# A change to a kernel

A Trainium2 kernel in Tile for eight cores. Each change is traced through the code before it is run; then its result is given, and at the end why.

## The inputs

From the reference program:

~~~python
kernel_name = 'mk_vit_tower_postln_d1_tok_img512_r4_fbab72'
~~~

The reference program's inputs, by name, type and shape, before any split over the cores:

~~~text
x: bfloat16 [64, 84, 84, 3]
L0_tok_conv_w: bfloat16 [16, 16, 15, 128]
L0_tok_conv_b: bfloat16 [128]
L0_tok_gamma: bfloat16 [128]
L0_tok_beta: bfloat16 [128]
L0_tok_dense_w: bfloat16 [128, 128]
L0_tok_dense_b: bfloat16 [128]
L0_attn_K1_w: bfloat16 [128, 128]
L0_attn_K1_b: bfloat16 [128]
L0_attn_Q1_w: bfloat16 [128, 128]
L0_attn_K2_w: bfloat16 [128, 128]
L0_attn_K2_b: bfloat16 [128]
L0_attn_Q2_w: bfloat16 [128, 128]
L0_attn_V_w: bfloat16 [128, 128]
L0_attn_lambda_q1: bfloat16 [8, 1]
L0_attn_lambda_k1: bfloat16 [8, 1]
L0_attn_lambda_q2: bfloat16 [8, 1]
L0_attn_lambda_k2: bfloat16 [8, 1]
L0_attn_gn_w: bfloat16 [128]
L0_attn_gn_b: bfloat16 [128]
L0_attn_out_w: bfloat16 [128, 128]
L0_attn_out_b: bfloat16 [128]
L0_ffn_gfc1_w: bfloat16 [128, 128]
L0_ffn_gfc1_b: bfloat16 [128]
L0_ffn_gfc2_w: bfloat16 [8, 128]
L0_ffn_gfc2_b: bfloat16 [8]
L0_ffn_W1: bfloat16 [512, 128]
L0_ffn_b1: bfloat16 [512]
L0_ffn_W2: bfloat16 [128, 512]
L0_ffn_b2: bfloat16 [128]
L0_ffn_ln_g: bfloat16 [128]
L0_ffn_ln_b: bfloat16 [128]
L0_ffn_tv_W1: bfloat16 [8, 512, 128]
L0_ffn_tv_b1: bfloat16 [8, 512]
L0_ffn_tv_W2: bfloat16 [8, 128, 512]
L0_ffn_tv_b2: bfloat16 [8, 128]
L0_ffn_tv_ln_g: bfloat16 [8, 128]
L0_ffn_tv_ln_b: bfloat16 [8, 128]
~~~

## The kernel

This version passes the check below. Lines that stand in the diff are not repeated here, as marked.

~~~python
import concourse.bass as bass
from concourse import mybir
from concourse.libnrt import PhysicalAddress
from concourse.replica_groups import logical_to_physical_core_id
from concourse.kernels.custom_comms.operand import get_peer_info
BF = mybir.dt.bfloat16
F32 = mybir.dt.float32
ACT = mybir.ActivationFunctionType
ALU = mybir.AluOpType
AX = mybir.AxisListType
def input_shard_spec():
    c8 = ("core_a", "core_b", "hbm")
    return {"x": (c8, None, None, None), "L0_ffn_tv_W1": (c8, None, None), "L0_ffn_tv_W2": (c8, None, None)}
def _t(h):
    return h[tuple(slice(None) for _ in h.shape)]
def _d(h, offset, dims):
    return bass.AP(_t(h).tensor, offset, [list(d) for d in dims])
def kernel(tc, ins, outs):
    nc = tc.nc
    I = lambda n: ins[n]
    out = outs[0]
    with tc.sbuf_pool(name="sb", bufs=1) as sb, tc.psum_pool(name="ps", bufs=1) as ps:
        ncnt = [0]
        def S(shape, dt, name):
            return sb.tile(shape, dt, name=name)
        def PB(bank, shape, dt, name):
            ncnt[0] += 1
            return ps.tile(shape, dt, name=f"{name}_{ncnt[0]}", offset=2048 * bank)
        nc.scalar.preload_act_table_set("natural_log_exp_and_others")
        xt = S([40, 5 + 18 * 252], BF, "xt")
        nc.vector.memset(xt[0:8, 0:257], 0.0)
        onesq = S([128, 512], BF, "onesq")
        nc.vector.memset(onesq[:], 1.0)
        wc = S([128, 2, 5, 384], BF, "wc")
        nc.sync.dma_start(out=xt[8:40, 2:4541], in_=_d(I("x"), 15 * 252 - 3, [[4032, 4], [21168, 8], [1, 4539]]))
        nc.sync.dma_start(out=xt[0:8, 257:4541], in_=_d(I("x"), 0, [[21168, 8], [1, 4284]]))
        for h in range(2):
            nc.sync.dma_start(
                out=wc[:, h, :, :],
                in_=_d(I("L0_tok_conv_w"), h * 128 * 1920, [[1920, 128], [1, 1920]]),
            )
        xq = S([40, 2, 18, 54], BF, "xq")
        xqc = S([40, 3 * 972 + 64], BF, "xqc")
        nc.vector.memset(xqc[:, 2916:2980], 0.0)
        wrm = PB(7, [128, 512], F32, "wrm")
        for i in range(8):
            nc.tensor.matmul(wrm[:], onesq[:, 0:128], onesq[:], start=True, stop=True)
        ident = S([128, 128], BF, "ident")
        nc.gpsimd.memset(ident[:], 1.0)
        nc.gpsimd.affine_select(out=ident[:], in_=ident[:], compare_op=ALU.is_equal, fill=0.0, base=0,
                                pattern=[[-1, 128]], channel_multiplier=1)
        PBASE = 56
        pm = S([128, 336], BF, "pm")
        nc.vector.memset(pm[:], 0.0)
        nc.vector.tensor_copy(
            pm[:, PBASE:PBASE + 144].rearrange("p (a b) -> p a b", a=8)[:, :, 0:16],
            ident[:].rearrange("p (a b) -> p a b", a=8),
        )
        vec = S([8, 128], BF, "vec")
        for i, n in enumerate(["L0_tok_dense_b", "L0_attn_out_b", "L0_tok_conv_b", "L0_tok_gamma", "L0_tok_beta",
                               "L0_attn_gn_w", "L0_attn_gn_b", "L0_ffn_gfc1_b"]):
            nc.gpsimd.dma_start(out=vec[i:i + 1, :], in_=_d(I(n), 0, [[128, 1], [1, 128]]))
        wn = S([128, 8, 128], BF, "wn")
        wnames = ["L0_attn_Q1_w", "L0_attn_Q2_w", "L0_attn_K1_w", "L0_attn_K2_w", "L0_attn_V_w", "L0_attn_out_w", "L0_ffn_gfc1_w"]
        dw = S([128, 128], BF, "dw")
        nc.sync.dma_start(out=dw[:], in_=_t(I("L0_tok_dense_w")))
        for i, n in enumerate(wnames):
            nc.sync.dma_start(out=wn[:, i, :], in_=_t(I(n)))
        nc.sync.dma_start(out=wn[0:8, 7, :], in_=_t(I("L0_ffn_gfc2_w")))
        w1n = S([128, 2, 4, 128], BF, "w1n")
        w2n = S([128, 2, 512], BF, "w2n")
        nc.sync.dma_start(out=w1n[:, 0, :, :], in_=_d(I("L0_ffn_tv_W1"), 0, [[512, 128], [1, 512]]))
        nc.sync.dma_start(out=w2n[:, 0, :], in_=_d(I("L0_ffn_tv_W2"), 0, [[512, 128], [1, 512]]))
        nc.sync.dma_start(out=w1n[:, 1, :, :], in_=_d(I("L0_ffn_W1"), 0, [[512, 128], [1, 512]]))
# ... lines 75 to 84 stand in the diff
        tvb1 = S([8, 512], BF, "tvb1")
        tvb2 = S([9, 128], BF, "tvb2")
        b1r = S([1, 512], BF, "b1r")
# ... lines 88 to 94 stand in the diff
        nc.sync.dma_start(out=b1r[:], in_=_d(I("L0_ffn_b1"), 0, [[512, 1], [1, 512]]))
        nc.sync.dma_start(out=tvb2[0:8, :], in_=_t(I("L0_ffn_tv_b2")))
# ... lines 97 to 107 stand in the diff
        nc.gpsimd.memset(qt[:], 0.0)
# ... lines 109 to 125 stand in the diff
            nc.gpsimd.memset(gmat[32 * g:32 * g + 32, 32 * g:32 * g + 32], 1.0 / 800.0)
# ... lines 127 to 132 stand in the diff
            if j == 0:
                nc.vector.memset(xq[:, 0, :, 0:3], 0.0)
        for j in (3, 4, 2):
            d_ = xqc[:, (j - 2) * 972:(j - 1) * 972].rearrange("p (c r x) -> p c r x", c=3, r=18)
            s_ = bass.AP(xt[:].tensor, 2 + 48 * j, [[xb, 40], [1, 3], [252, 18], [3, 18]])
            if j == 2:
                nc.vector.tensor_copy(d_, s_)
            else:
                nc.scalar.activation(d_, s_, ACT.Copy)
        xk = S([126, 3, 3, 200], BF, "xk")
        xkf = xk[:].rearrange("p g c t -> p (g c) t")
        xp = PB(0, [128, 2, 1024], BF, "xp")
        GR = [7, 7, 4]
        def xtr(j, t):
            g, c = divmod(t, 3)
            n = GR[g]
            m = 18 * n
            if j < 2:
                src = bass.AP(xq[:].tensor, j * 972 + g * 378 + c, [[xq[:].ap[0][0], 40], [3, m]])
            else:
                m = 128
                src = xqc[:, (j - 2) * 972 + c * 324 + g * 126:(j - 2) * 972 + c * 324 + g * 126 + 128]
            bk, tt = (0, t) if t < 5 else (1, t - 5)
            nc.tensor.transpose(xp[0:m, bk, tt * 200 + j * 40:tt * 200 + j * 40 + 40], src, ident[0:40, 0:40])
        we = S([128, 3, 384], BF, "we")
        SH = [(0, 0), (0, -1), (0, 1), (-1, 0), (1, 0)]
        fp = [PB(4 + g, [128, 384], F32, "fp") for g in range(3)]
        M = [128, 128, 72]
        folds = [(hf, g, i) for hf, g in [(0, 0), (0, 1), (1, 1), (1, 2)] for i in range(5)]
        def fold(hf, g, i):
            a, b = SH[i]
            off = PBASE + (7 * g - 8 * hf - 1 - a) * 18 - 1 - b
            nc.tensor.matmul(fp[g][0:M[g], :], pm[:, off:off + M[g]],
                             bass.AP(wc[:].tensor, hf * 1920 + i * 384, [[wc[:].ap[0][0], 128], [1, 384]]),
                             start=(i == 0 and (hf == 0 or g == 2)), stop=(i == 4 and (hf == 1 or g == 0)))
        for j in (0, 1, 3, 2, 4):
            for t in range(9):
                xtr(j, t)
        for f in folds:
            fold(*f)
        nc.vector.tensor_copy(xkf[:, 0:5, :], xp[0:126, 0, 0:1000].rearrange("p (t c) -> p t c", t=5))
        nc.scalar.activation(xkf[:, 5:6, :], xp[0:126, 1, 0:200].rearrange("p (t c) -> p t c", t=1), ACT.Copy)
        nc.scalar.activation(we[:, 0, :], fp[0][:], ACT.Copy)
        nc.scalar.activation(xkf[0:72, 6:9, :], xp[0:72, 1, 200:800].rearrange("p (t c) -> p t c", t=3), ACT.Copy)
# ... lines 177 to 225 stand in the diff
            K = [126, 126, 72][g]
            nc.tensor.matmul(yp[:], we[0:K, g, c * 128:c * 128 + 128], xk[0:K, g, c, :], start=(t == 0), stop=(t == 8))
# ... lines 228 to 235 stand in the diff
        nc.scalar.activation(sq[:], yc[:], ACT.Square)
        vp = PB(5, [128, 200], F32, "vp")
        nc.tensor.matmul(vp[:], onesq[:, 0:128], sq[:], start=True, stop=True)
        rs1 = S([128, 200], F32, "rs1")
        nc.scalar.activation(rs1[:], vp[:], ACT.Ln, bias=epst[:, 0:1], scale=1.0 / 128.0)
# ... lines 241 to 249 stand in the diff
        for u, dst in enumerate([wown, wbase]):
            tpw = PB(u, [128, 8, 128], BF, "tw")
            for ft in range(4):
                nc.tensor.transpose(tpw[:, ft, :], w1n[:, u, ft, :], ident[:])
                nc.tensor.transpose(tpw[:, 4 + ft, :], w2n[:, u, :].rearrange("p (f t) -> p t f", t=4)[:, ft, :], ident[:])
            if u == 0:
                nc.vector.tensor_copy(dst[:], tpw[:])
            else:
                nc.scalar.activation(dst[:, 0:4], tpw[:, 0:4], ACT.Copy)
                nc.scalar.activation(dst[:, 4:8], tpw[:, 4:8], ACT.Copy)
        with tc.collective(replica_groups=[list(range(8))], shared_outs=[wall[:]], sems=1) as cc:
            (recv,) = cc.sems
# ... lines 262 to 481 stand in the diff
~~~

## The check

Each version is built for the chip and then run in the instruction-level simulator with its race detector on. The run must end, and the outputs must be finite and agree with the reference within bounds. A version can fail by a data race, a semaphore race, a deadlock, NaN or inf, wrong values, a read of memory that it has not written, or a refusal by the build. The simulator fills memory that was never written with NaN and refuses most reads of bytes that still belong to an earlier tile. Tile gives a tile its slot at its first write; tiles of one tag take their slots in the order in which the code first writes them, while other ready work may be reordered; a deadlock over slots is found when the kernel is built.

## Change 1, to the kernel above

~~~diff
--- before.py
+++ after.py
@@ -75,10 +75,9 @@
         nc.sync.dma_start(out=w2n[:, 1, :], in_=_t(I("L0_ffn_W2")))
         cen = S([128, 128], BF, "cen")
         nc.gpsimd.tensor_scalar_add(cen[:], ident[:], -1.0 / 128.0)
-        kbrow = S([1, 2, 8, 2, 16], BF, "kbrow")
-        nc.gpsimd.memset(kbrow[:], 0.0)
+        kbrow = S([1, 8, 2, 16], BF, "kbrow")
         for m, n in enumerate(["L0_attn_K1_b", "L0_attn_K2_b"]):
-            nc.gpsimd.dma_start(out=kbrow[:, m, :, m, :], in_=_d(I(n), 0, [[128, 1], [16, 8], [1, 16]]))
+            nc.gpsimd.dma_start(out=kbrow[:, :, m, :], in_=_d(I(n), 0, [[128, 1], [16, 8], [1, 16]]))
         lamr = S([1, 4, 8], BF, "lamr")
         for i, n in enumerate(["L0_attn_lambda_q1", "L0_attn_lambda_q2", "L0_attn_lambda_k1", "L0_attn_lambda_k2"]):
             nc.gpsimd.dma_start(out=lamr[:, i, :], in_=_d(I(n), 0, [[8, 1], [1, 8]]))
@@ -88,7 +87,6 @@
         gb2c = S([8, 1], BF, "gb2c")
         gb2r = S([1, 8], BF, "gb2r")
         lnt = S([9, 2, 128], BF, "lnt")
-        lnr = S([1, 2, 128], BF, "lnr")
         nc.gpsimd.dma_start(out=gb2r[:], in_=_d(I("L0_ffn_gfc2_b"), 0, [[8, 1], [1, 8]]))
         nc.gpsimd.dma_start(out=gb2c[:], in_=_d(I("L0_ffn_gfc2_b"), 0, [[1, 8], [1, 1]]))
         nc.sync.dma_start(out=tvb1[:], in_=_t(I("L0_ffn_tv_b1")))
@@ -97,11 +95,12 @@
         nc.sync.dma_start(out=tvb2[8:9, :], in_=_d(I("L0_ffn_b2"), 0, [[128, 1], [1, 128]]))
         for i, (a, b) in enumerate([("L0_ffn_tv_ln_g", "L0_ffn_ln_g"), ("L0_ffn_tv_ln_b", "L0_ffn_ln_b")]):
             nc.sync.dma_start(out=lnt[0:8, i, :], in_=_t(I(a)))
-            nc.sync.dma_start(out=lnr[:, i, :], in_=_d(I(b), 0, [[128, 1], [1, 128]]))
             nc.sync.dma_start(out=lnt[8:9, i, :], in_=_d(I(b), 0, [[128, 1], [1, 128]]))
-        wq = S([128, 8, 2, 16], BF, "wq")
-        wk = S([128, 2, 8, 2, 16], BF, "wk")
-        nc.gpsimd.memset(wk[:], 0.0)
+        mrow = S([1, 2, 8, 2, 8], BF, "mrow")
+        nc.gpsimd.memset(mrow[:], 0.0)
+        mv_ = mrow[:].rearrange("p m a b c -> p m (a b c)").rearrange("p m (a t d) -> p m a t d", a=4, t=2)
+        for m in range(2):
+            nc.gpsimd.memset(mv_[:, m, :, m, :], 1.0)
         zt = S([128, 8, 32], BF, "zt")
         nc.gpsimd.memset(zt[:], 0.0)
         qt = S([128, 2, 8, 32], BF, "qt")
@@ -109,17 +108,13 @@
         kbd = S([128, 2, 8, 2, 25], BF, "kbd")
         vbd = S([128, 8, 2, 4, 16], BF, "vbd")
         nc.gpsimd.memset(vbd[:], 0.0)
-        at = [S([128, 2, 4, 32], BF, f"at{T}") for T in range(2)]
+        at = [S([128, 2, 2, 4, 32], BF, f"at{T}") for T in range(2)]
         for T in range(2):
             nc.gpsimd.memset(at[T][:], 0.0)
-        gx = S([9, 2, 25, 4], BF, "gx")
-        nc.gpsimd.memset(gx[:], 1.0)
-        coef = S([9, 100], BF, "coef")
-        nc.gpsimd.memset(coef[:], 1.0)
-        nc.gpsimd.affine_select(out=coef[:], in_=coef[:], compare_op=ALU.is_ge, fill=-8.0, base=7,
-                                pattern=[[0, 100]], channel_multiplier=-1)
-        onef = S([1, 128], F32, "onef")
-        nc.gpsimd.memset(onef[:], 1.0)
+        hones = S([128, 64], BF, "hones")
+        nc.gpsimd.memset(hones[:], 0.0)
+        for a in range(4):
+            nc.gpsimd.memset(hones[32 * a:32 * a + 32, 16 * a:16 * a + 16], 1.0)
         gmat = S([128, 128], F32, "gmat")
         nc.gpsimd.memset(gmat[:], 0.0)
         for g in range(4):
@@ -127,6 +122,16 @@
         epst = S([128, 2], F32, "epst")
         nc.vector.memset(epst[:, 0:1], 1e-3)
         nc.vector.memset(epst[:, 1:2], 1e-5)
+        gx = S([9, 2, 25, 4], BF, "gx")
+        nc.gpsimd.memset(gx[:], 1.0)
+        coef = S([9, 100], F32, "coef")
+        nc.gpsimd.memset(coef[:], 0.03)
+        nc.gpsimd.affine_select(out=coef[:], in_=coef[:], compare_op=ALU.is_ge, fill=1.0 - 8 * 0.03, base=7,
+                                pattern=[[0, 100]], channel_multiplier=-1)
+        lnf = S([9, 2, 128], F32, "lnf")
+        nc.gpsimd.tensor_copy(lnf[:], lnt[:])
+        onef = S([1, 128], F32, "onef")
+        nc.gpsimd.memset(onef[:], 1.0)
         xb = xt[:].ap[0][0]
         for j in range(2):
             nc.vector.tensor_copy(xq[:, j], bass.AP(xt[:].tensor, 2 + 48 * j, [[xb, 40], [252, 18], [1, 54]]))
@@ -177,49 +182,81 @@
         nc.vector.tensor_copy(we[:, 1, :], fp[1][:])
         nc.scalar.activation(we[0:72, 2, :], fp[2][0:72, :], ACT.Copy)
         cp = PB(3, [128, 512], F32, "cp")
+        wp = PB(2, [128, 8, 128], BF, "wp")
+        for i in range(5):
+            nc.tensor.transpose(wp[:, i, :], wn[:, i, :], ident[:])
+        wqk = S([128, 2, 8, 2, 16], BF, "wqk")
+        for u in range(2):
+            nc.vector.tensor_copy(wqk[:, u].rearrange("p h m d -> p m h d"), wp[:, 2 * u:2 * u + 2, :].rearrange("p m (h d) -> p m h d", h=8))
+        dwp = PB(0, [128, 128], BF, "dwp")
+        nc.tensor.transpose(dwp[:], dw[:], ident[:])
+        dwT = S([128, 128], BF, "dwT")
+        nc.scalar.activation(dwT[:], dwp[:], ACT.Copy)
         nc.tensor.matmul(cp[:, 272:280], vec[:], ident[0:8, 0:8], start=True, stop=True)
         colb = S([128, 8], BF, "colb")
         nc.scalar.activation(colb[:], cp[:, 272:280], ACT.Copy)
         cf = S([128, 8], F32, "cf")
         nc.vector.tensor_copy(cf[:], cp[:, 272:280])
-        wp = PB(2, [128, 8, 128], BF, "wp")
-        for i in range(7):
-            nc.tensor.transpose(wp[:, i, :], wn[:, i, :], ident[:])
-        nc.tensor.transpose(wp[:, 7, 0:8], wn[0:8, 7, :], ident[0:8, 0:8])
-        nc.vector.tensor_copy(wq[:].rearrange("p h m d -> p m h d"), wp[:, 0:2, :].rearrange("p m (h d) -> p m h d", h=8))
-        nc.vector.tensor_copy(bass.AP(wk[:].tensor, 0, [[wk[:].ap[0][0], 128], [272, 2], [32, 8], [1, 16]]),
-                              wp[:, 2:4, :].rearrange("p m (h d) -> p m h d", h=8))
-        wrest = S([128, 392], BF, "wrest")
-        nc.scalar.activation(wrest[:], wp[:].rearrange("p i d -> p (i d)")[:, 512:904], ACT.Copy)
-        wv, wo, wg1, wg2 = wrest[:, 0:128], wrest[:, 128:256], wrest[:, 256:384], wrest[:, 384:392]
-        wos = S([128, 128], BF, "wos")
-        nc.gpsimd.tensor_scalar_mul(wos[:], wo, cf[:, 5:6])
+        wcp = PB(1, [128, 512], F32, "wcp")
+        nc.tensor.matmul(wcp[:], dwT[:], wqk[:].rearrange("p u h m d -> p (u h m d)"), start=True, stop=True)
+        wcq = S([128, 2, 2, 128], BF, "wcq")
+        nc.scalar.activation(wcq[:].rearrange("p u g d -> p (u g d)"), wcp[:], ACT.Copy, scale=cf[:, 3:4])
         wd = S([128, 128], BF, "wd")
         nc.gpsimd.tensor_scalar_mul(wd[:], dw[:], cf[:, 3:4])
-        nc.tensor.matmul(cp[:, 0:1], dw[:], colb[:, 4:5], start=True, stop=True)
+        nc.tensor.matmul(cp[:, 290:291], dw[:], colb[:, 4:5], start=True, stop=True)
         zb = S([128, 1], F32, "zb")
-        nc.vector.tensor_add(zb[:], cp[:, 0:1], cf[:, 0:1])
-        nc.tensor.matmul(cp[0:1, 128:256], colb[:, 4:5], dw[:], start=True, stop=False)
-        nc.tensor.matmul(cp[0:1, 128:256], colb[:, 6:7], wo, start=False, stop=False)
-        nc.tensor.matmul(cp[0:1, 128:256], onesq[0:2, 0:1], vec[0:2, :], start=False, stop=True)
-        crow = S([1, 128], BF, "crow")
-        nc.scalar.activation(crow[:], cp[0:1, 128:256], ACT.Copy)
-        for ft in range(4):
-            nc.tensor.matmul(cp[:, 280 + ft:281 + ft], b1r[:].rearrange("p (f t) -> p t f", t=4)[:, ft, :], onesq[0:1, 0:1], start=True, stop=True)
-        b1f = S([128, 4], F32, "b1f")
-        nc.scalar.activation(b1f[:], cp[:, 280:284], ACT.Copy)
-        lmul = S([1, 2, 8], F32, "lmul")
-        nc.gpsimd.tensor_mul(lmul[:], lamr[:, 0:2, :], lamr[:, 2:4, :])
-        lexp = S([1, 2, 8], F32, "lexp")
-        nc.scalar.activation(lexp[:], lmul[:], ACT.Exp)
-        lrow = S([1, 2, 8], F32, "lrow")
-        nc.gpsimd.memset(lrow[:], 1.0)
-        nc.gpsimd.tensor_sub(lrow[:, 1, :], lexp[:, 1, :], lexp[:, 0, :])
-        nc.gpsimd.tensor_scalar_add(lrow[:, 1, :], lrow[:, 1, :], -0.2)
-        nc.tensor.matmul(cp[:, 256:272], onef[:], lrow[:].rearrange("p a b -> p (a b)"), start=True, stop=True)
-        lamt = S([128, 4, 2, 2], F32, "lamt")
-        nc.vector.tensor_copy(lamt[:].rearrange("p a g m -> p m g a"),
-                              cp[:, 256:272].rearrange("p (m g a) -> p m g a", m=2, g=2))
+        nc.vector.tensor_add(zb[:], cp[:, 290:291], cf[:, 0:1])
+        zbb = S([128, 1], BF, "zbb")
+        nc.vector.tensor_add(zbb[:], cp[:, 290:291], cf[:, 0:1])
+        for g in range(2):
+            w_ = wqk[:].rearrange("p u h m d -> p (u h m d)")
+            nc.tensor.matmul(cp[:, 284 + g:285 + g], w_[:, g * 128:g * 128 + 128], zbb[:], start=True, stop=True)
+            nc.tensor.matmul(cp[:, 286 + g:287 + g], w_[:, 256 + g * 128:384 + g * 128], zbb[:], start=True, stop=False)
+            nc.tensor.matmul(cp[:, 286 + g:287 + g], kbrow[:].rearrange("p h m d -> p (h m d)")[:, g * 128:g * 128 + 128], onesq[0:1, 0:1], start=False, stop=True)
+        for m in range(2):
+            nc.tensor.matmul(cp[:, 288 + m:289 + m], mrow[:, m].rearrange("p a b c -> p (a b c)"), onesq[0:1, 0:1], start=True, stop=True)
+        qkc = S([128, 6], F32, "qkc")
+        nc.vector.tensor_copy(qkc[:], cp[:, 284:290])
+        kbm = S([128, 2], F32, "kbm")
+        nc.vector.tensor_scalar_mul(kbm[:], qkc[:, 4:6], qkc[:, 3:4])
+        def late_prep():
+            for i in range(6, 7):
+                nc.tensor.transpose(wp[:, i, :], wn[:, i, :], ident[:])
+            nc.tensor.transpose(wp[:, 7, 0:8], wn[0:8, 7, :], ident[0:8, 0:8])
+            nc.tensor.transpose(wp[:, 5, :], wn[:, 5, :], ident[:])
+            wrest = S([128, 392], BF, "wrest")
+            nc.scalar.activation(wrest[:], wp[:].rearrange("p i d -> p (i d)")[:, 512:904], ACT.Copy)
+            wo = wrest[:, 128:256]
+            nc.tensor.matmul(cp[:, 0:128], dwT[:], cen[:], start=True, stop=True)
+            nc.tensor.matmul(cp[:, 128:256], wn[:, 5, :], cen[:], start=True, stop=True)
+            wdC = S([128, 128], BF, "wdC")
+            nc.scalar.activation(wdC[:], cp[:, 0:128], ACT.Copy, scale=cf[:, 3:4])
+            wosC = S([128, 128], BF, "wosC")
+            nc.scalar.activation(wosC[:], cp[:, 128:256], ACT.Copy, scale=cf[:, 5:6])
+            nc.tensor.matmul(cp[:, 291:292], wo, colb[:, 6:7], start=True, stop=True)
+            c1 = S([128, 1], F32, "c1")
+            nc.vector.tensor_add(c1[:], cp[:, 291:292], cf[:, 1:2])
+            c2 = S([128, 1], BF, "c2")
+            nc.vector.tensor_add(c2[:], c1[:], zb[:])
+            nc.tensor.matmul(cp[:, 292:293], cen[:], c2[:], start=True, stop=True)
+            for ft in range(4):
+                nc.tensor.matmul(cp[:, 280 + ft:281 + ft], b1r[:].rearrange("p (f t) -> p t f", t=4)[:, ft, :], onesq[0:1, 0:1], start=True, stop=True)
+            lmul = S([1, 2, 8], F32, "lmul")
+            nc.gpsimd.tensor_mul(lmul[:], lamr[:, 0:2, :], lamr[:, 2:4, :])
+            lexp = S([1, 2, 8], F32, "lexp")
+            nc.scalar.activation(lexp[:], lmul[:], ACT.Exp)
+            lneg = S([1, 8, 1], F32, "lneg")
+            nc.gpsimd.tensor_sub(lneg[:, :, 0], lexp[:, 1, :], lexp[:, 0, :])
+            nc.gpsimd.tensor_scalar_add(lneg[:], lneg[:], -0.2)
+            l16 = S([1, 8, 16], F32, "l16")
+            nc.gpsimd.tensor_copy(l16[:], lneg[:].to_broadcast([1, 8, 16]))
+            nc.tensor.matmul(cp[:, 293:294], l16[:].rearrange("p a b -> p (a b)"), onef[:, 0:1], start=True, stop=True)
+            nc.tensor.matmul(cp[:, 294:302], onesq[0:1, 0:128], gb2r[:], start=True, stop=True)
+            lc = S([128, 22], F32, "lc")
+            nc.vector.tensor_copy(lc[:], cp[:, 280:302])
+            gb2f = S([8, 1], F32, "gb2f")
+            nc.gpsimd.tensor_copy(gb2f[:], gb2c[:])
+            return wrest, wdC, wosC, lc, gb2f
         yp = PB(7, [128, 200], F32, "yp")
         for t in range(9):
             g, c = divmod(t, 3)
@@ -228,8 +265,7 @@
         yb = S([128, 8, 25], BF, "yb")
         ypv = yp[:].rearrange("p (j i b) -> p b i j", j=5, i=5)
         ybv = yb[:].rearrange("p b (i j) -> p b i j", i=5)
-        nc.scalar.activation(ybv[:, 0:4], ypv[:, 0:4], ACT.Identity, bias=cf[:, 2:3])
-        nc.vector.tensor_scalar_add(ybv[:, 4:8], ypv[:, 4:8], cf[:, 2:3])
+        nc.vector.tensor_scalar_add(ybv, ypv, cf[:, 2:3])
         yc = PB(4, [128, 200], F32, "yc")
         nc.tensor.matmul(yc[:], cen[:], yb[:].rearrange("p b s -> p (b s)"), start=True, stop=True)
         sq = S([128, 200], BF, "sq")
@@ -241,9 +277,181 @@
         nc.scalar.activation(rs1[:], rs1[:], ACT.Exp, scale=-0.5)
         yn = S([128, 200], BF, "yn")
         nc.vector.tensor_mul(yn[:], yc[:], rs1[:])
-        zp = PB(7, [128, 200], F32, "zp")
+        qp = PB(6, [128, 2, 200], F32, "qp")
+        kp = PB(7, [128, 2, 200], F32, "kp")
+        for g in range(2):
+            nc.tensor.matmul(qp[:, g, :], wcq[:, 0, g, :], yn[:], start=True, stop=True)
+            nc.tensor.matmul(kp[:, g, :], wcq[:, 1, g, :], yn[:], start=True, stop=True)
+        for g in range(2):
+            nc.scalar.activation(qt[:, g, :, 0:25], qp[:, g, :].rearrange("p (b s) -> p b s", b=8), ACT.Identity, bias=qkc[:, g:g + 1])
+            for m in range(2):
+                src = kp[:, g, :].rearrange("p (b s) -> p b s", b=8)
+                if g == 1 and m == 1:
+                    nc.scalar.activation(kbd[:, g, :, m, :], src, ACT.Identity, bias=kbm[:, m:m + 1], scale=qkc[:, 4 + m:5 + m])
+                else:
+                    nc.vector.tensor_scalar(kbd[:, g, :, m, :], src, qkc[:, 2 + g:3 + g], qkc[:, 4 + m:5 + m], op0=ALU.add, op1=ALU.mult)
+        sp = PB(4, [128, 4, 512], F32, "sp")
+        for T in range(2):
+            for i4 in range(4):
+                b = T * 4 + i4
+                for hg in range(2):
+                    for a in range(4):
+                        o_ = sp[32 * i4:32 * i4 + 32, a, T * 100 + hg * 50:T * 100 + hg * 50 + 50]
+                        nc.tensor.matmul(o_, qt[32 * a:32 * a + 32, hg, b, :],
+                                         kbd[32 * a:32 * a + 32, hg, b].rearrange("p m k -> p (m k)"),
+                                         start=True, stop=True, tile_position=(32 * a, 32 * i4))
+        def smax(T):
+            sv = sp[:, :, T * 100:T * 100 + 100].rearrange("p a (g k) -> p a g k", k=25)
+            mx = S([128, 4, 4, 1], F32, f"mx{T}")
+            nc.vector.tensor_reduce(out=mx[:, :, :, 0], in_=sv, op=ALU.max, axis=AX.X)
+            e0 = S([128, 4, 4, 25], F32, f"e0{T}")
+            nc.vector.tensor_sub(e0[:], sv, mx[:].to_broadcast([128, 4, 4, 25]))
+            nc.scalar.activation(at[T][:, :, :, :, 0:25].rearrange("p g m a k -> p a (g m) k"), e0[:], ACT.Exp, scale=0.25)
+        smax(0)
+        zp = PB(3, [128, 200], F32, "zp")
         nc.tensor.matmul(zp[:], wd[:], yn[:], start=True, stop=True)
         nc.scalar.activation(zt[:, :, 0:25], zp[:].rearrange("p (b s) -> p b s", b=8), ACT.Identity, bias=zb[:, 0:1])
+        wrest, wdC, wosC, lc, gb2f = late_prep()
+        wv, wg1, wg2 = wrest[:, 0:128], wrest[:, 256:384], wrest[:, 384:392]
+        vps = PB(2, [128, 8, 2, 16], F32, "vps")
+        for b in range(8):
+            for a in range(4):
+                nc.tensor.matmul(vps[32 * a:32 * a + 32, b], zt[:, b, :],
+                                 wv.rearrange("p (g a d) -> p a g d", g=2, a=4)[:, a], start=True, stop=True)
+        for a in range(4):
+            e = slice(32 * a, 32 * a + 32)
+            nc.scalar.activation(vbd[e, :, :, a, :], vps[e], ACT.Copy)
+        smax(1)
+        on = S([128, 2, 25, 4], BF, "on")
+        def attn(T):
+            tp = PB(T, [128, 4, 128], BF, f"tp{T}")
+            for q in range(4):
+                nc.tensor.transpose(tp[:, q, :], at[T][:].rearrange("p g m a k -> p (g m) (a k)")[:, q, :], ident[:])
+            att = S([128, 2, 2, 128], BF, f"att{T}")
+            nc.vector.tensor_copy(att[:, 0].rearrange("p m q -> p (m q)"), tp[:, 0:2, :].rearrange("p m q -> p (m q)"))
+            nc.scalar.activation(att[:, 1].rearrange("p m q -> p (m q)"), tp[:, 2:4, :].rearrange("p m q -> p (m q)"), ACT.Copy)
+            atv = att[:].rearrange("p g m (i q) -> p g m i q", i=4)
+            op = PB(2 + T, [128, 2, 2, 4, 32], F32, f"op{T}")
+            for hg in range(2):
+                h = slice(64 * hg, 64 * hg + 64)
+                nc.tensor.matmul(op[h, 1, :, :, 0:25], hones[:], atv[:, hg, :, :, 0:25], start=True, stop=True)
+                for i4 in range(4):
+                    nc.tensor.matmul(op[h, 0, :, i4, 0:25], vbd[:, T * 4 + i4, hg].rearrange("p a d -> p (a d)"),
+                                     atv[:, hg, :, i4, 0:25], start=True, stop=True)
+            rS = S([128, 2, 4, 25], F32, f"rS{T}")
+            nc.scalar.activation(rS[:], op[:, 1, :, :, 0:25], ACT.Ln)
+            nc.scalar.activation(rS[:], rS[:], ACT.Exp, scale=-1.0)
+            ow = S([128, 2, 4, 25], F32, f"ow{T}")
+            nc.vector.tensor_mul(ow[:], op[:, 0, :, :, 0:25], rS[:])
+            o = S([128, 4, 25], F32, f"o{T}")
+            nc.vector.scalar_tensor_tensor(o[:], ow[:, 1], lc[:, 13:14], ow[:, 0], op0=ALU.mult, op1=ALU.add)
+            osq = S([128, 4, 25], F32, f"osq{T}")
+            nc.scalar.activation(osq[:], o[:], ACT.Square)
+            st = S([128, 2, 4], F32, f"st{T}")
+            nc.vector.tensor_reduce(out=st[:, 0, :], in_=o[:], op=ALU.add, axis=AX.X)
+            nc.vector.tensor_reduce(out=st[:, 1, :], in_=osq[:], op=ALU.add, axis=AX.X)
+            gp = PB(4 + T, [128, 8, 1], F32, f"gp{T}")
+            nc.tensor.matmul(gp[:, :, 0], gmat[:], st[:].rearrange("p a b -> p (a b)"), start=True, stop=True)
+            gv = S([128, 4], F32, f"gv{T}")
+            nc.scalar.activation(gv[:], gp[:, 0:4, 0], ACT.Square)
+            nc.vector.tensor_sub(gv[:], gp[:, 4:8, 0], gv[:])
+            grs = S([128, 4, 1], F32, f"grs{T}")
+            nc.scalar.activation(grs[:, :, 0], gv[:], ACT.Ln, bias=epst[:, 1:2])
+            nc.scalar.activation(grs[:], grs[:], ACT.Exp, scale=-0.5)
+            oc = S([128, 4, 25], F32, f"oc{T}")
+            nc.vector.tensor_sub(oc[:], o[:], gp[:, 0:4, :].to_broadcast([128, 4, 25]))
+            nc.vector.tensor_mul(on[:, T].rearrange("p s i -> p i s"), oc[:], grs[:].to_broadcast([128, 4, 25]))
+        hx = S([128, 2, 25, 4], BF, "hx")
+        def ln2(T):
+            rp = PB(6 + T, [128, 100], F32, f"rp{T}")
+            nc.tensor.matmul(rp[:], wdC[:], yn[:].rearrange("p (t i s) -> p t s i", t=2, i=4)[:, T], start=True, stop=False)
+            nc.tensor.matmul(rp[:], wosC[:], on[:, T].rearrange("p s i -> p (s i)"), start=False, stop=True)
+            s2 = S([128, 100], BF, f"s2{T}")
+            nc.scalar.activation(s2[:], rp[:], ACT.Square, bias=lc[:, 12:13])
+            v2 = PB(4 + T, [128, 100], F32, f"v2{T}")
+            nc.tensor.matmul(v2[:], onesq[:, 0:128], s2[:], start=True, stop=True)
+            r2 = S([128, 100], F32, f"r2{T}")
+            nc.scalar.activation(r2[:], v2[:], ACT.Ln, bias=epst[:, 1:2], scale=1.0 / 128.0)
+            nc.scalar.activation(r2[:], r2[:], ACT.Exp, scale=-0.5)
+            nc.vector.scalar_tensor_tensor(hx[:, T].rearrange("p s i -> p (s i)"), rp[:], lc[:, 12:13], r2[:], op0=ALU.add, op1=ALU.mult)
+        G = [S([128, 8, 4], BF, f"G{T}") for T in range(2)]
+        xg = [S([128, 8, 25, 4], BF, f"xg{T}") for T in range(2)]
+        def gscale(dst, src, T, e0=0, e1=8):
+            n = e1 - e0
+            s_ = bass.AP(src.tensor, src.offset, [[src.ap[0][0], 128], [0, n], [4, 25], [1, 4]])
+            g_ = bass.AP(G[T][:].tensor, 4 * e0, [[G[T][:].ap[0][0], 128], [4, n], [0, 25], [1, 4]])
+            nc.vector.tensor_mul(dst[:, e0:e1], s_, g_)
+        def gates(T):
+            hT = hx[:, T].rearrange("p s i -> p (s i)")
+            gh = PB(6 + T, [128, 100], F32, f"gh{T}")
+            nc.tensor.matmul(gh[:], wg1, hT, start=True, stop=True)
+            ghr = S([128, 25, 4], F32, f"ghr{T}")
+            nc.scalar.activation(ghr[:].rearrange("p s i -> p (s i)"), gh[:], ACT.Relu, bias=cf[:, 7:8])
+            ghs = S([128, 4], F32, f"ghs{T}")
+            nc.vector.tensor_reduce(out=ghs[:], in_=ghr[:].rearrange("p s i -> p i s"), op=ALU.add, axis=AX.X)
+            pr = S([128, 8, 4], BF, f"pr{T}")
+            wg2b = bass.AP(wrest[:].tensor, 384, [[wrest[:].ap[0][0], 128], [1, 8], [0, 4]])
+            ghsb = bass.AP(ghs[:].tensor, 0, [[ghs[:].ap[0][0], 128], [0, 8], [1, 4]])
+            nc.vector.tensor_mul(pr[:], wg2b, ghsb)
+            ghb = S([128, 4], BF, f"ghb{T}")
+            nc.gpsimd.tensor_copy(ghb[:], ghs[:])
+            gq = PB(4 + T, [128, 64], F32, f"gq{T}")
+            nc.tensor.matmul(gq[:, 0:32], onesq[:, 0:128], pr[:].rearrange("p e b -> p (e b)"), start=True, stop=True)
+            nc.tensor.matmul(gq[0:8, 32:36], wg2, ghb[:], start=True, stop=True)
+            gb = bass.AP(lc[:].tensor, 14, [[lc[:].ap[0][0], 128], [1, 8], [0, 4]])
+            nc.vector.scalar_tensor_tensor(G[T][:], gq[:, 0:32].rearrange("p (e b) -> p e b", e=8), 1.0 / 25.0, gb, op0=ALU.mult, op1=ALU.add)
+            gscale(xg[T], hx[:, T], T, 0, 4)
+            gscale(xg[T], hx[:, T], T, 4, 8)
+            gqb = bass.AP(gq[:].tensor, gq[:].offset + 32, [[gq[:].ap[0][0], 8], [0, 25], [1, 4]])
+            nc.scalar.activation(gx[0:8, T], gqb, ACT.Identity, bias=gb2f[:, 0:1], scale=1.0 / 25.0)
+        lp = None
+        lng = S([100, 128], F32, "lng")
+        mine = S([100, 2, 128], BF, "mine")
+        hr = [S([128, 4, 100], BF, f"hr{T}") for T in range(2)]
+        hg_ = [[S([128, 8, 25, 4], BF, f"hg{T}{ft}") for ft in range(4)] for T in range(2)]
+        fo, hq = [None, None], [None, None]
+        def rstd(varap, eps_i, name):
+            r = S([varap.shape[0], 1], F32, name)
+            nc.scalar.activation(r[:], varap, ACT.Ln, bias=epst[0:varap.shape[0], eps_i:eps_i + 1])
+            nc.scalar.activation(r[:], r[:], ACT.Exp, scale=-0.5)
+            return r
+        def stats(src, name):
+            s6 = S([100, 6], F32, name + "s")
+            nc.vector.bn_stats(s6[:], src)
+            mv = S([100, 2], F32, name + "m")
+            nc.vector.bn_aggr(mv[:], s6[:])
+            return mv
+        def f1(T, ft):
+            fps = PB(ft % 2, [128, 100], F32, f"f1{T}{ft}")
+            nc.tensor.matmul(fps[:], wbase[:, ft, :], hx[:, T].rearrange("p s i -> p (s i)"), start=True, stop=False)
+            for e in range(8):
+                nc.tensor.matmul(fps[:], wall[:, e, ft, :], xg[T][:, e].rearrange("p s i -> p (s i)"), start=False, stop=False)
+            nc.tensor.matmul(fps[:], tvb1[:].rearrange("p (f t) -> p t f", t=4)[:, ft, :], gx[0:8, T].rearrange("p s i -> p (s i)"), start=False, stop=True)
+            nc.scalar.activation(hr[T][:, ft, :], fps[:], ACT.Relu, bias=lc[:, ft:ft + 1])
+            gscale(hg_[T][ft], hr[T][:, ft, :], T)
+        def f2(T, ft):
+            if ft == 0:
+                fo[T] = PB(2 + T, [100, 128], F32, f"fo{T}")
+                nc.tensor.matmul(fo[T][:], hx[:, T].rearrange("p s i -> p (s i)"), ident[:], start=True, stop=False)
+                nc.tensor.matmul(fo[T][:], gx[:, T].rearrange("p s i -> p (s i)"), tvb2[:], start=False, stop=False)
+            nc.tensor.matmul(fo[T][:], hr[T][:, ft, :], wbase[:, 4 + ft, :], start=False, stop=False)
+            for e in range(8):
+                nc.tensor.matmul(fo[T][:], hg_[T][ft][:, e].rearrange("p s i -> p (s i)"), wall[:, e, 4 + ft, :],
+                                 start=False, stop=(ft == 3 and e == 7))
+        def resid(T):
+            hq[T] = PB(6 + T, [100, 128], F32, f"hq{T}")
+            nc.tensor.matmul(hq[T][:], coef[:], lnf[:, 1, :], start=True, stop=False)
+            nc.tensor.matmul(hq[T][:], hx[:, T].rearrange("p s i -> p (s i)"), ident[:], start=False, stop=True)
+        def ln34(T):
+            mv = stats(fo[T][:], f"l3{T}")
+            r = rstd(mv[:, 1:2], 1, f"r3{T}")
+            t1 = S([100, 128], F32, f"t1{T}")
+            nc.vector.scalar_tensor_tensor(t1[:], fo[T][:], mv[:, 0:1], lng[:], op0=ALU.subtract, op1=ALU.mult)
+            t2 = S([100, 128], F32, f"t2{T}")
+            nc.vector.scalar_tensor_tensor(t2[:], t1[:], r[:, 0:1], hq[T][:], op0=ALU.mult, op1=ALU.add)
+            mv = stats(t2[:], f"l4{T}")
+            r = rstd(mv[:, 1:2], 1, f"r4{T}")
+            nc.vector.tensor_scalar(mine[:, T, :], t2[:], mv[:, 0:1], r[:, 0:1], op0=ALU.subtract, op1=ALU.mult)
         wown = S([128, 8, 128], BF, "wown")
         wbase = S([128, 8, 128], BF, "wbase")
         wall = S([128, 8, 8, 128], BF, "wall")
@@ -262,220 +470,41 @@
             inc = cc.remote_dma_broadcast_einops(wall[:].rearrange("p e w d -> p e (w d)"), wown[:].rearrange("p w d -> p (w d)"),
                                                  remote_sem=recv, repeat="R p f -> S p R f")
             cc.wait_inc(recv, inc, acquire=[wall[:]])
-        ztv = zt[:, :, 0:25]
-        qp = PB(6, [128, 2, 8, 25], F32, "qp")
-        for hg in range(2):
-            nc.tensor.matmul(qp[:, hg], wq[:, hg * 4:hg * 4 + 4].rearrange("p a m d -> p (a m d)"), ztv, start=True, stop=True)
-        kp = PB(4, [128, 2, 512], F32, "kp")
-        for hg in range(2):
-            for m in range(2):
-                o_ = kp[:, hg, m * 200:m * 200 + 200]
-                nc.tensor.matmul(o_, wk[:, m, hg * 4:hg * 4 + 4].rearrange("p a m d -> p (a m d)"), ztv, start=True, stop=False)
-                nc.tensor.matmul(o_, kbrow[:, m, hg * 4:hg * 4 + 4].rearrange("p a m d -> p (a m d)"),
-                                 bass.AP(onesq[:].tensor, 0, [[onesq[:].ap[0][0], 1], [0, 2], [1, 100]]), start=False, stop=True)
-        vps = PB(0, [128, 8, 2, 16], F32, "vps")
-        for b in range(8):
-            for a in range(4):
-                nc.tensor.matmul(vps[32 * a:32 * a + 32, b], zt[:, b, :],
-                                 wv.rearrange("p (g a d) -> p a g d", g=2, a=4)[:, a], start=True, stop=True)
-        nc.scalar.activation(qt[:, :, :, 0:25], qp[:], ACT.Copy)
-        for hg in range(2):
-            dst = kbd[:, hg].rearrange("p b m k -> p m b k")
-            srcv = kp[:, hg, 0:400].rearrange("p (m b k) -> p m b k", m=2, b=8)
-            if hg == 0:
-                nc.vector.tensor_copy(dst, srcv)
-            else:
-                nc.scalar.activation(dst, srcv, ACT.Copy)
-        vv = vps[:]
-        for a in range(4):
-            e = slice(32 * a, 32 * a + 32)
-            if a % 2 == 0:
-                nc.vector.tensor_copy(vbd[e, :, :, a, :], vv[e])
-            else:
-                nc.scalar.activation(vbd[e, :, :, a, :], vv[e], ACT.Copy)
-        sp = PB(4, [128, 4, 512], F32, "sp")
+        attn(0)
+        attn(1)
+        ln2(0)
+        gates(0)
+        ln2(1)
+        gates(1)
+        f1(0, 0); f1(0, 1); f2(0, 0); f1(0, 2); f2(0, 1); f1(0, 3); f2(0, 2)
+        f1(1, 0); f2(0, 3); f1(1, 1); f2(1, 0); f1(1, 2); f2(1, 1); f1(1, 3); f2(1, 2); f2(1, 3)
+        lp = PB(6, [100, 128], F32, "lp")
+        nc.tensor.matmul(lp[:], coef[:], lnf[:, 0, :], start=True, stop=True)
+        nc.scalar.activation(lng[:], lp[:], ACT.Copy)
         for T in range(2):
-            for i4 in range(4):
-                b = T * 4 + i4
-                for hg in range(2):
-                    for a in range(4):
-                        o_ = sp[32 * i4:32 * i4 + 32, a, T * 100 + hg * 50:T * 100 + hg * 50 + 50]
-                        nc.tensor.matmul(o_, qt[32 * a:32 * a + 32, hg, b, :],
-                                         kbd[32 * a:32 * a + 32, hg, b].rearrange("p m k -> p (m k)"),
-                                         start=True, stop=True, tile_position=(32 * a, 32 * i4))
-        ap_ = [None, None]
-        for T in range(2):
-            sv = sp[:, :, T * 100:T * 100 + 100].rearrange("p a (g k) -> p a g k", k=25)
-            mx = S([128, 4, 4, 1], F32, f"mx{T}")
-            nc.vector.tensor_reduce(out=mx[:, :, :, 0], in_=sv, op=ALU.max, axis=AX.X)
-            e0 = S([128, 4, 4, 25], F32, f"e0{T}")
-            nc.vector.tensor_sub(e0[:], sv, mx[:].to_broadcast([128, 4, 4, 25]))
-            e1 = S([128, 4, 4, 25], BF, f"e1{T}")
-            nc.scalar.activation(e1[:], e0[:], ACT.Exp, scale=0.25)
-            sm = S([128, 4, 4, 1], F32, f"sm{T}")
-            nc.vector.tensor_reduce(out=sm[:, :, :, 0], in_=e1[:], op=ALU.add, axis=AX.X)
-            nc.vector.reciprocal(sm[:], sm[:])
-            nc.vector.tensor_mul(sm[:, :, :, 0], sm[:, :, :, 0], lamt[:].rearrange("p a g m -> p a (g m)"))
-            e2 = S([128, 4, 2, 2, 25], BF, f"e2{T}")
-            nc.vector.tensor_mul(e2[:].rearrange("p a g m k -> p a (g m) k"), e1[:], sm[:].to_broadcast([128, 4, 4, 25]))
-            nc.vector.tensor_add(at[T][:, :, :, 0:25].rearrange("p g a k -> p a g k"), e2[:, :, :, 0, :], e2[:, :, :, 1, :])
-            tp = PB(T, [128, 2, 128], BF, f"tp{T}")
-            for hg in range(2):
-                nc.tensor.transpose(tp[:, hg, :], at[T][:, hg].rearrange("p a k -> p (a k)"), ident[:])
-            att = S([128, 2, 128], BF, f"att{T}")
-            nc.scalar.activation(att[:], tp[:], ACT.Copy)
-            ap_[T] = att
-        op = PB(0, [128, 2, 512], F32, "op")
-        for T in range(2):
-            for i4 in range(4):
-                for hg in range(2):
-                    nc.tensor.matmul(op[64 * hg:64 * hg + 64, T, i4 * 25:i4 * 25 + 25],
-                                     vbd[:, T * 4 + i4, hg].rearrange("p a d -> p (a d)"),
-                                     ap_[T][:, hg, 32 * i4:32 * i4 + 25], start=True, stop=True)
-        opv = op[:, :, 0:100].rearrange("p t (i s) -> p t i s", i=4)
-        st = S([128, 2, 8], F32, "st")
-        osq = S([128, 2, 4, 25], F32, "osq")
-        nc.scalar.activation(osq[:], opv, ACT.Square)
-        nc.vector.tensor_reduce(out=st[:, 0, :].rearrange("p (t i) -> p t i", t=2), in_=opv, op=ALU.add, axis=AX.X)
-        nc.vector.tensor_reduce(out=st[:, 1, :].rearrange("p (t i) -> p t i", t=2), in_=osq[:], op=ALU.add, axis=AX.X)
-        gp = PB(4, [128, 16], F32, "gp")
-        nc.tensor.matmul(gp[:], gmat[:], st[:].rearrange("p a b -> p (a b)"), start=True, stop=True)
-        gm = S([128, 2, 4, 1], F32, "gm")
-        nc.vector.tensor_copy(gm[:, :, :, 0], gp[:, 0:8].rearrange("p (t i) -> p t i", t=2))
-        gv = S([128, 8], F32, "gv")
-        nc.vector.tensor_mul(gv[:], gm[:].rearrange("p t i o -> p (t i o)"), gm[:].rearrange("p t i o -> p (t i o)"))
-        nc.vector.tensor_sub(gv[:], gp[:, 8:16], gv[:])
-        nc.scalar.activation(gv[:], gv[:], ACT.Ln, bias=epst[:, 1:2])
-        grs = S([128, 2, 4, 1], F32, "grs")
-        nc.scalar.activation(grs[:].rearrange("p t i o -> p (t i o)"), gv[:], ACT.Exp, scale=-0.5)
-        oc = S([128, 2, 4, 25], F32, "oc")
-        nc.vector.tensor_sub(oc[:], opv, gm[:].to_broadcast([128, 2, 4, 25]))
-        on = S([128, 2, 4, 25], BF, "on")
-        nc.vector.tensor_mul(on[:], oc[:], grs[:].to_broadcast([128, 2, 4, 25]))
-        h1 = S([100, 2, 128], BF, "h1")
-        hx = S([128, 2, 25, 4], BF, "hx")
-        def rstd(varap, eps_i, name):
-            r = S([varap.shape[0], 1], F32, name)
-            nc.scalar.activation(r[:], varap, ACT.Ln, bias=epst[0:varap.shape[0], eps_i:eps_i + 1])
-            nc.scalar.activation(r[:], r[:], ACT.Exp, scale=-0.5)
-            return r
-        def stats(src, name):
-            s6 = S([100, 6], F32, name + "s")
-            nc.vector.bn_stats(s6[:], src)
-            mv = S([100, 2], F32, name + "m")
-            nc.vector.bn_aggr(mv[:], s6[:])
-            return mv
-        for T in range(2):
-            rp = PB(5 + T, [100, 128], F32, f"rp{T}")
-            nc.tensor.matmul(rp[:], yn[:, T * 100:T * 100 + 100], wd[:], start=True, stop=False)
-            nc.tensor.matmul(rp[:], onesq[0:1, 0:100], crow[:], start=False, stop=False)
-            nc.tensor.matmul(rp[:], on[:, T].rearrange("p i s -> p (i s)"), wos[:], start=False, stop=True)
-            mv = stats(rp[:], f"l2{T}")
-            r = rstd(mv[:, 1:2], 1, f"r2{T}")
-            nc.vector.tensor_scalar(h1[:, T, :], rp[:], mv[:, 0:1], r[:, 0:1], op0=ALU.subtract, op1=ALU.mult)
-            hp = PB(7, [128, 100], BF, f"hp{T}")
-            nc.tensor.transpose(hp[:], h1[:, T, :], ident[0:100, 0:100])
-            nc.vector.tensor_copy(hx[:, T].rearrange("p s i -> p i s"), hp[:].rearrange("p (i s) -> p i s", i=4))
-        hxf = hx[:].rearrange("p t s i -> p (t s i)")
-        gh = PB(4, [128, 200], F32, "gh")
-        nc.tensor.matmul(gh[:], wg1, hxf, start=True, stop=True)
-        ghr = S([128, 2, 25, 4], F32, "ghr")
-        nc.scalar.activation(ghr[:].rearrange("p t s i -> p (t s i)"), gh[:], ACT.Relu, bias=cf[:, 7:8])
-        ghs = S([128, 8], F32, "ghs")
-        nc.vector.tensor_reduce(out=ghs[:].rearrange("p (t i) -> p t i", t=2), in_=ghr[:].rearrange("p t s i -> p t i s"), op=ALU.add, axis=AX.X)
-        ghb = S([128, 8], BF, "ghb")
-        nc.vector.tensor_copy(ghb[:], ghs[:])
-        pr = S([128, 8, 8], BF, "pr")
-        wg2b = bass.AP(wrest[:].tensor, 384, [[wrest[:].ap[0][0], 128], [1, 8], [0, 8]])
-        ghsb = bass.AP(ghs[:].tensor, 0, [[ghs[:].ap[0][0], 128], [0, 8], [1, 8]])
-        nc.vector.tensor_mul(pr[:], wg2b, ghsb)
-        gq = PB(4, [128, 128], F32, "gq")
-        nc.tensor.matmul(gq[:, 0:64], onesq[:, 0:128], pr[:].rearrange("p e b -> p (e b)"), start=True, stop=True)
-        nc.tensor.matmul(gq[0:8, 64:72], wg2, ghb[:], start=True, stop=True)
-        G = S([128, 8, 8], BF, "G")
-        nc.vector.scalar_tensor_tensor(G[:].rearrange("p e b -> p (e b)"), gq[:, 0:64], 1.0 / 25.0, gate_bias(nc, sb, ps, S, PB, gb2r, onesq)[:], op0=ALU.mult, op1=ALU.add)
-        gb2f = S([8, 1], F32, "gb2f")
-        nc.vector.tensor_copy(gb2f[:], gb2c[:])
-        gT = S([8, 8], F32, "gT")
-        nc.vector.tensor_scalar(gT[:], gq[0:8, 64:72], 1.0 / 25.0, gb2f[:, 0:1], op0=ALU.mult, op1=ALU.add)
-        gTb = bass.AP(gT[:].tensor, 0, [[gT[:].ap[0][0], 8], [4, 2], [0, 25], [1, 4]])
-        nc.vector.tensor_copy(gx[0:8], gTb)
-        xg = S([128, 8, 2, 25, 4], BF, "xg")
-        def gscale(dst, src, T):
-            pstep = src.ap[0][0]
-            s_ = bass.AP(src.tensor, src.offset + T * 100, [[pstep, 128], [0, 8], [4, 25], [1, 4]])
-            g_ = bass.AP(G[:].tensor, T * 4, [[G[:].ap[0][0], 128], [8, 8], [0, 25], [1, 4]])
-            nc.vector.tensor_mul(dst[:, :, T], s_, g_)
-        for T in range(2):
-            gscale(xg, hx[:], T)
-        fo = [PB(5 + T, [100, 128], F32, f"fo{T}") for T in range(2)]
-        for T in range(2):
-            nc.tensor.matmul(fo[T][:], hx[:, T].rearrange("p s i -> p (s i)"), ident[:], start=True, stop=False)
-            nc.tensor.matmul(fo[T][:], gx[:, T].rearrange("p s i -> p (s i)"), tvb2[:], start=False, stop=False)
-        hr = S([128, 4, 200], BF, "hr")
-        hg_ = [S([128, 8, 2, 25, 4], BF, f"hg{ft}") for ft in range(4)]
-        def f1(ft):
-            fps = PB(ft % 2, [128, 200], F32, f"f1{ft}")
-            nc.tensor.matmul(fps[:], wbase[:, ft, :], hxf, start=True, stop=False)
-            nc.tensor.matmul(fps[:], tvb1[:].rearrange("p (f t) -> p t f", t=4)[:, ft, :], gx[0:8].rearrange("p t s i -> p (t s i)"), start=False, stop=False)
-            for e in range(8):
-                nc.tensor.matmul(fps[:], wall[:, e, ft, :], xg[:, e].rearrange("p t s i -> p (t s i)"), start=False, stop=(e == 7))
-            nc.scalar.activation(hr[:, ft, :], fps[:], ACT.Relu, bias=b1f[:, ft:ft + 1])
-            for T in range(2):
-                gscale(hg_[ft], hr[:, ft, :].rearrange("p (t s i) -> p t s i", t=2, s=25), T)
-        def f2(ft):
-            for T in range(2):
-                nc.tensor.matmul(fo[T][:], hr[:, ft, T * 100:T * 100 + 100], wbase[:, 4 + ft, :], start=False, stop=False)
-                for e in range(8):
-                    nc.tensor.matmul(fo[T][:], hg_[ft][:, e, T].rearrange("p s i -> p (s i)"), wall[:, e, 4 + ft, :],
-                                     start=False, stop=(ft == 3 and e == 7))
-        f1(0); f1(1); f2(0); f1(2); f2(1); f1(3); f2(2); f2(3)
-        lp = PB(7, [100, 2, 256], F32, "lp")
-        nc.tensor.matmul(lp[:, 0, :], coef[:], lnt[:].rearrange("p a b -> p (a b)"), start=True, stop=True)
-        nc.tensor.matmul(lp[:, 1, :], onesq[0:1, 0:100], lnr[:].rearrange("p a b -> p (a b)"), start=True, stop=True)
-        lg = S([100, 2, 128], F32, "lg")
-        nc.scalar.activation(lg[:].rearrange("p a b -> p (a b)"), lp[:, 0, :], ACT.Copy, scale=0.03)
-        nc.vector.tensor_add(lg[:].rearrange("p a b -> p (a b)"), lg[:].rearrange("p a b -> p (a b)"), lp[:, 1, :])
-        mine = S([100, 2, 128], BF, "mine")
-        hl = S([100, 2, 128], F32, "hl")
-        hq = PB(4, [100, 2, 128], F32, "hq")
-        for T in range(2):
-            nc.tensor.matmul(hq[:, T, :], hx[:, T].rearrange("p s i -> p (s i)"), ident[:], start=True, stop=True)
-            nc.vector.tensor_add(hl[:, T, :], hq[:, T, :], lg[:, 1, :])
-        for T in range(2):
-            mv = stats(fo[T][:], f"l3{T}")
-            r = rstd(mv[:, 1:2], 1, f"r3{T}")
-            t1 = S([100, 128], F32, f"t1{T}")
-            nc.vector.scalar_tensor_tensor(t1[:], fo[T][:], mv[:, 0:1], lg[:, 0, :], op0=ALU.subtract, op1=ALU.mult)
-            t2 = S([100, 128], F32, f"t2{T}")
-            nc.vector.scalar_tensor_tensor(t2[:], t1[:], r[:, 0:1], hl[:, T, :], op0=ALU.mult, op1=ALU.add)
-            mv = stats(t2[:], f"l4{T}")
-            r = rstd(mv[:, 1:2], 1, f"r4{T}")
-            nc.vector.tensor_scalar(mine[:, T, :], t2[:], mv[:, 0:1], r[:, 0:1], op0=ALU.subtract, op1=ALU.mult)
-        every = S([100, 2, 8, 128], BF, "every")
-        nc.gpsimd.memset(every[:], 0.0)
-        with tc.collective(replica_groups=[list(range(8))], shared_outs=[every[:]], sems=2) as cc:
+            resid(T)
+        ln34(0)
+        ln34(1)
+        land = tc.dram_tile([1600, 128], BF, name="land")
+        ld = land[:]
+        zz = S([128, 1600], BF, "zz")
+        nc.gpsimd.memset(zz[:], 0.0)
+        nc.sync.dma_start(out=bass.AP(ld.tensor, ld.offset, [[1600, 128], [1, 1600]]), in_=zz[:])
+        with tc.collective(replica_groups=[list(range(8))], shared_outs=[ld], sems=2) as cc:
             for arm in tc.SwitchCoreId([mybir.EngineType.Pool], n=256):
                 rank = arm.logical % 8
                 base = arm.logical - rank
                 addr = [PhysicalAddress.from_phys(logical_to_physical_core_id(base + r, arm.node_id_4), arm.node_id_4) for r in range(8)]
                 to = get_peer_info(arm.pa, addr[0])
                 for T in range(2):
-                    cc.remote_dma(every[:, T, rank, :], mine[:, T, :], remote_sem=cc.sems[T], pid=to.peer_pid,
+                    dst = bass.AP(ld.tensor, ld.offset + rank * 25600 + T * 12800, [[128, 25], [3200, 4], [1, 128]])
+                    cc.remote_dma(dst, mine[:, T, :], remote_sem=cc.sems[T], pid=to.peer_pid,
                                   routing_id=to.peer_routing_id, dma_engine_mask=to.peer_dma_mask)
                 if rank == 0:
                     inc = sum(get_peer_info(p, addr[0]).peer_dma_mask.bit_count() for p in addr)
                     for T in range(2):
-                        cc.wait_inc(cc.sems[T], inc, acquire=[every[:, T]])
+                        cc.wait_inc(cc.sems[T], inc, acquire=[bass.AP(ld.tensor, ld.offset + T * 12800, [[25600, 8], [1, 12800]])])
         for T in range(2):
-            for i4 in range(4):
-                src = bass.AP(every[:].tensor, i4 * every[:].ap[0][0] + T * 1024, [[4 * every[:].ap[0][0], 25], [128, 8], [1, 128]])
-                (nc.sync if i4 % 2 == 0 else nc.scalar).dma_start(
-                    out=_d(out, T * 12800 + i4 * 3200, [[128, 25], [25600, 8], [1, 128]]), in_=src)
-def gate_bias(nc, sb, ps, S, PB, gb2r, onesq):
-    bp = PB(3, [128, 8], F32, "bp")
-    nc.tensor.matmul(bp[:], onesq[0:1, 0:128], gb2r[:], start=True, stop=True)
-    b = S([128, 64], F32, "b2bc")
-    src = bass.AP(bp[:].tensor, bp[:].offset, [[bp[:].ap[0][0], 128], [1, 8], [0, 8]])
-    nc.vector.tensor_copy(b[:].rearrange("p (e b) -> p e b", e=8), src)
-    return b
+            (nc.sync if T == 0 else nc.scalar).dma_start(
+                out=_d(out, T * 12800, [[25600, 8], [1600, 8], [1, 1600]]),
+                in_=bass.AP(ld.tensor, ld.offset + T * 12800, [[25600, 8], [1600, 8], [1, 1600]]))
~~~

### Trace

1. The hunks in order.
 - Constants: `kbrow` becomes [1,8,2,16]. `lnr`, `wq` and `wk` go. `mrow`, `hones`, `lnf` and an F32 `coef` come in. `at` gains an m axis.
 - Weights: `wqk`, `dwT`, `wcp` (bank 1), `dwp` (bank 0), `wcq`, `qkc` and `kbm` are new, and much of the rest moves into `late_prep`, on `cp` (bank 3) and `wp` (bank 2).
 - Conv bias: one vector instruction replaces two.
 - Attention: Q and K come straight from `yn` (`qp` bank 6, `kp` bank 7), `sp` takes banks 4 to 7, `zp` bank 3, `vps` bank 2. `attn`, `ln2`, `gates`, `f1`, `f2`, `resid` and `ln34` work per T.
 - Ending: the gather lands in the DRAM tile `land`, not in SBUF `every`.

2. Constants. `kbrow` loses its memset, but the two DMAs, `kbrow[:, :, m, :]` for m = 0 and 1, write all 256 elements. `mrow` viewed as (a=4, t=2, d=16) gets ones at t = m, so partition 32a+16m+d is marked. Old `coef` held 1 and -8, scaled by 0.03, with `lnr` added. New: rows 0 to 7 hold 0.03 and row 8 holds 1-0.24 = 0.76. Row 8 formerly gave -0.24 plus 1. Equal. `lnf` copies `lnt`, whose nine rows are all written by DMA first.

3. Folded weights. `wqk[:, u]` takes `wp` slots 2u and 2u+1; the transposes `range(5)` write slots 0 to 4 before. `dwT.T @ wqk` is `dw @ wqk`, indexed by input channel, and `scale=cf[:, 3:4]` is gamma on that channel. The bias is `wqk.T @ zbb`, where `zbb` is `beta@dw + dense_b`. That is what `wq.T @ zt` gave. Columns 284 to 289 of `cp` are all written before `qkc` reads them.

4. Do accumulation groups disturb each other in `cp`? For g=0, column 284 starts and stops, then 286 starts, then the `kbrow` matmul adds with `start=False`. Nothing starts between the two writes to 286. The Trainium skill's PSUM page says a start clears written-bits over the bank and not data, so finished columns survive. Closed for the code order.

5. Bank reuse in the front. `xp` covers banks 0 and 1 (2 × 1024 bf16 = 4096 bytes) and its last reads are the `xkf` copies, before `dwp` and `wcp`. `qp` in bank 6 follows `fp[2]`; `kp` in bank 7 follows `yp`, read by the `ybv` add. `sp` needs banks 4 to 7: `yc` ends at `yn`, `vp` at `rs1`, `qp` and `kp` at `qt` and `kbd`, all written before the matmuls of `sp`.

6. Does `zp = PB(3, ...)` meet a live tile? `cp` also lies in bank 3. The order is `smax(0)`, the `zp` matmul, the `zt` activation, then `late_prep()`, which writes `cp[:, 0:128]` and whose last access to `cp` is `nc.vector.tensor_copy(lc[:], cp[:, 280:302])`. So `zp` is first written, in code order, before `cp` has its last access, and must wait for it. Is there a cycle? `late_prep` reads `wn`, `wp`, `dwT`, `cen`, `cf`, `colb`, `zb`, `b1r`, `lamr`, `gb2r` and `gb2c`. `zb` comes from `cp[:, 290:291]`, not from `zp`. None of its inputs is `zt` or `zp`. Other ready work may be reordered, so `late_prep` can run ahead of the `zp` matmul. No data cycle, but the build must lift that block past a blocked instruction on both PE and ACT.

7. Does anything `late_prep` needs wait on `zp`? Its `wp` slots 5, 6 and 7 lie in bank 2; the next tile there, `vps`, is first written after `late_prep` in code order and needs `zt`. It waits for `wp`, not the reverse. Closed as a graph; reordering remains the risk.

8. `late_prep` values. `wn[:,5].T @ cen` is `wo @ cen`; scaling rows by `cf[:, 5:6]` matches old `wos`, centred. `lc` spans 280 to 301: 280 to 283 are `b1`, 284 to 290 are earlier, 291 `wo` bias, 292 centred bias (index 12), 293 lambda (13), 294 to 301 gate bias (14 on). All written, and indices 12, 13 and 14 are the ones read.

9. Masking K. For g=0, `(src + qkc[:,2]) * qkc[:,4+m]`. For g=1, m=1, ACT computes `mask*src + kbm`, with `kbm = mask*qkc[:,3]`. The same value.

10. Softmax. `sp` columns are T*100+hg*50+m*25+k, so `(g k)` gives four (hg, m) rows; the target `p a (g m) k` agrees. Padding k 25 to 31 of `at` is zero by memset. Rows q 25 to 31 come from zeros in `qt`, so scores are 0 and exp is 1. No NaN.

11. `attn(0)`: four transposes into `tp`, 1024 bytes. `hones` sums over k for head a into columns 16a on. The out slice `op[h, 1, :, :, 0:25]` is 2×4×25 = 200, as is the moving operand; `op` is exactly 2048 bytes. Every read element of both halves is written for hg = 0 and 1. The sum is at least about 1, so `Ln` is finite. Lambda on partition 16h+d matches 64hg+16a+d. `attn(1)` uses `op` bank 3, after `zp`.

12. `ln2` to `ln34`. `yn` columns (t i s) are read as s, i, the layout of `on`. `hx` has one PSUM input (`rp`) and one SBUF (`r2`); likewise `ow`, `G`, `oc` and `t2`. Banks: `rp`, `gh`, `lp`, `hq` follow each other in 6 and 7; `gp`, `v2`, `gq` in 4 and 5, after `smax(1)` has read `sp`; `fo` in 2 and 3 after `op`; `fps` in 0 and 1. GpSimd touches SBUF only (`ghb`, `lmul`, `l16`, `gb2f`, `lnf`). `gx` row 8 stays 1.

13. The ending. Zeros reach `land` by DMA before the collective names `shared_outs=[ld]`. Destination for rank r, T: r*25600 + T*12800 + s*128 + i*3200; source partition is 4s+i. Rank 7, T=1 ends at 7*25600+12800+12799 = 204799, the last element of 1600×128. The two `acquire` patterns cover disjoint halves, and the output DMAs read those offsets. `inc` still counts the same eight senders' engine masks. Whether a core's zero fill precedes a peer's write rests on the collective's handshake over `ld`. The peers' contributions are disjoint.

14. Weighing. No certain fault. The first risk is `zp` in bank 3 against the late writes of `cp`, which would be a build deadlock if the late block could not move ahead; the closing line is the input list of `late_prep`, which never names `zp` or `zt`. The second is the remote write into DRAM. The forecast is a pass.

Verdict before the run: it passes the check (chance of passing: 64 in 100).

### Result

The version passed the check.

## Why change 1 passed

A near version read memory that it had not written, or went out of bounds:

~~~text
concourse.bass_interp.WorkerFailure: Worker process crashed during simulation: 1 (exit code 1), 3 (exit code 1)
Worker 1 raised RuntimeError: Attempt to read data for psum tensor cp_6_304 (id: 6) accessed memory that's partially uninitialized
(The other workers' errors are in this exception's `raised`, and on stderr.)
~~~

From that version to this one:

~~~diff
--- before.py
+++ after.py
@@ -252,7 +252,7 @@
             nc.gpsimd.tensor_copy(l16[:], lneg[:].to_broadcast([1, 8, 16]))
             nc.tensor.matmul(cp[:, 293:294], l16[:].rearrange("p a b -> p (a b)"), onef[:, 0:1], start=True, stop=True)
-            nc.tensor.matmul(cp[:, 296:304], onesq[0:1, 0:128], gb2r[:], start=True, stop=True)
-            lc = S([128, 24], F32, "lc")
-            nc.vector.tensor_copy(lc[:], cp[:, 280:304])
+            nc.tensor.matmul(cp[:, 294:302], onesq[0:1, 0:128], gb2r[:], start=True, stop=True)
+            lc = S([128, 22], F32, "lc")
+            nc.vector.tensor_copy(lc[:], cp[:, 280:302])
             gb2f = S([8, 1], F32, "gb2f")
             nc.gpsimd.tensor_copy(gb2f[:], gb2c[:])
@@ -399,5 +399,5 @@
             nc.tensor.matmul(gq[:, 0:32], onesq[:, 0:128], pr[:].rearrange("p e b -> p (e b)"), start=True, stop=True)
             nc.tensor.matmul(gq[0:8, 32:36], wg2, ghb[:], start=True, stop=True)
-            gb = bass.AP(lc[:].tensor, 16, [[lc[:].ap[0][0], 128], [1, 8], [0, 4]])
+            gb = bass.AP(lc[:].tensor, 14, [[lc[:].ap[0][0], 128], [1, 8], [0, 4]])
             nc.vector.scalar_tensor_tensor(G[T][:], gq[:, 0:32].rearrange("p (e b) -> p e b", e=8), 1.0 / 25.0, gb, op0=ALU.mult, op1=ALU.add)
             gscale(xg[T], hx[:, T], T, 0, 4)
@@ -488,4 +488,7 @@
         land = tc.dram_tile([1600, 128], BF, name="land")
         ld = land[:]
+        zz = S([128, 1600], BF, "zz")
+        nc.gpsimd.memset(zz[:], 0.0)
+        nc.sync.dma_start(out=bass.AP(ld.tensor, ld.offset, [[1600, 128], [1, 1600]]), in_=zz[:])
         with tc.collective(replica_groups=[list(range(8))], shared_outs=[ld], sems=2) as cc:
             for arm in tc.SwitchCoreId([mybir.EngineType.Pool], n=256):
~~~

The easiest place to break was the packed column range of `cp` that `nc.vector.tensor_copy(lc[:], cp[:, 280:302])` reads. Every one of its 22 columns needs a writer: 280 to 283 from the `b1r` loop, 284 to 289 from the `g` and `m` loops, 290 from `dw`, 291 from `wo`, 292 from `cen`, 293 from `l16`, and 294 to 301 from `nc.tensor.matmul(cp[:, 294:302], onesq[0:1, 0:128], gb2r[:], start=True, stop=True)`. That last line closes the range, and `gb` reads `lc` from index 14, which is column 294.

The near version put the gate bias in `cp[:, 296:304]` and copied `cp[:, 280:304]`, so columns 294 and 295 had no writer in the printed lines. The message names psum tensor `cp` as "partially uninitialized", which fits that copy; it does not print the reading instruction, but of all the printed reads of `cp` only that copy reaches a column without a writer. The rule comes from the check: a version can fail by a read of memory that it has not written.

The near version also lacked the `zz` fill of `land`. Its message names only `cp`, so no run shows what the missing fill alone would do.

On a chip. No chip run of this version is shown, and a pass in the simulator leaves that open.

The trace in hindsight. The forecast was right. Step 8 decided it: it tallied columns 280 to 301, and the recount of the columns agrees. Step 6's doubt about `zp` and `cp` in bank 3 is settled for the build: no slot deadlock was found. Step 13 left the order of the zero fill and the peers' writes to the collective's handshake, which is a guess; the passing run settles it for the simulator only. Step 13's last address, 204799, recounts correctly. Step 7's claim that `vps` waits for `wp` holds, since `vps` reads `wrest`. Step 8's closing words, that indices 12, 13 and 14 are the ones read, are false: `f1` also reads indices 0 to 3 through `bias=lc[:, ft:ft + 1]`, and `gb` reads 14 to 21; all of these are written, so the verdict stands. Step 6's input list leaves out `ident`, `onesq` and `onef`, none of which comes from `zp` or `zt`.

To carry over. When small results are packed into columns of one PSUM tile and one copy takes the whole range, list the writer of every column and recheck the offsets by which the copy is later read.
